# A change to a kernel

A Trainium2 kernel in Tile for eight cores. Each change is traced through the code before it is run; then its result is given, and at the end why.

## The inputs

From the reference program:

~~~python
kernel_name = 'mk_hybrid_d1_jaxref_r4_8af4b9'
~~~

The reference program's inputs, by name, type and shape, before any split over the cores:

~~~text
L0_attn_a_x: bfloat16 [16, 512, 256]
L0_attn_a_w_qkv: bfloat16 [768, 256]
L0_attn_a_w_out: bfloat16 [256, 256]
L0_attn_a_b_out: bfloat16 [256]
L0_attn_b_Wk: bfloat16 [256, 256]
L0_attn_b_bk: bfloat16 [256]
L0_attn_b_gk: bfloat16 [256]
L0_attn_b_betak: bfloat16 [256]
L0_attn_b_Wq: bfloat16 [256, 256]
L0_attn_b_bq: bfloat16 [256]
L0_attn_b_gq: bfloat16 [256]
L0_attn_b_betaq: bfloat16 [256]
L0_attn_b_Wv: bfloat16 [256, 256]
L0_attn_b_bv: bfloat16 [256]
L0_attn_b_gv: bfloat16 [256]
L0_attn_b_betav: bfloat16 [256]
L0_ffn_router_w: bfloat16 [256, 8]
L0_ffn_w1: bfloat16 [256, 1024]
L0_ffn_b1: bfloat16 [1024]
L0_ffn_w2: bfloat16 [1024, 256]
L0_ffn_b2: bfloat16 [256]
~~~

## The kernel

This version passes the check below. Parts that the changes do not touch are left out, as marked.

~~~python
import concourse.bass as bass
import concourse.tile as tile
from concourse import mybir
from concourse.masks import make_identity
from concourse.libnrt import PhysicalAddress, get_dma_mask_from_physical, logical_to_physical_core_id
from contextlib import ExitStack
BF = mybir.dt.bfloat16
F32 = mybir.dt.float32
ACT = mybir.ActivationFunctionType
ALU = mybir.AluOpType
AX = mybir.AxisListType
ENG = mybir.EngineType
P = 128
B = 2
T = 4
D = 256
F = 1024
EPS = 1e-5
HOPS = {"PE": {"PE": 0, "ACT": 197, "DVE": 197, "POOL": 197}, "ACT": {"PE": 215, "ACT": 143, "DVE": 150, "POOL": 170},
        "DVE": {"PE": 207, "ACT": 130, "DVE": 128, "POOL": 155}, "POOL": {"PE": 150, "ACT": 80, "DVE": 75, "POOL": 103}}
HOP = 190
TICK = 3413.3
COLD, WARM, HELD = 0.834, 0.417, 0.513
BUSY = 3060
WINDOW = 20
RELU_ON_ACT = ("ek00", "eq11", "ek11", "eq00", "ek10")
SPLIT = ("m0", "o0", "o1")
PATIENCE = 0
LEAD = {"a": 6800, "m": -500, "b": 9000, "o": -100}
CAPS = {"pkq": 5}
ENGINES = ("PE", "ACT", "DVE", "POOL")
TUNE = {"a0.at": 539, "a0.den": 1828, "a0.e": 2908, "a0.e1": -4624, "a0.k": 3243, "a0.ksbd": 4603, "a0.kvbd": 4252,
        "a0.mv": -1095, "a0.pd": -453, "a0.pk": -203, "a0.pkv": 2800, "a0.pn": -2868, "a0.pq": -5848, "a0.pt": -969,
        "a0.pv": 694, "a0.rl": -2969, "a0.rs": 741, "a0.st": 3481, "a0.xT": -1532, "a0.z": 5128, "a1.at": -286,
        "a1.den": -384, "a1.k": 1107, "a1.ksbd": -231, "a1.kvbd": 1634, "a1.mv": -3134, "a1.pd": -3319, "a1.pk": 1127,
        "a1.pn": -109, "a1.po": 1659, "a1.pq": 1012, "a1.pt": -451, "a1.rl": -3524, "a1.rs": -1800, "a1.st": 3612,
        "a1.x1": 4051, "a1.xT": -762, "a1.z": 206, "b0.k1": 2719, "b0.kq": 164, "b0.mv": 1767, "b0.nm": 2394, "b0.p1":
        -2014, "b0.pT": 1102, "b0.pr": 4113, "b0.pre": 1851, "b0.pss": 821, "b0.pt": -2341, "b0.ptp": -665, "b0.rb":
        -856, "b0.ri": 5184, "b0.rs": 1756, "b0.rv": 114, "b0.sq": -189, "b0.st": -5879, "b0.vb": -305, "b0.x3": 1993,
        "b0.xT": 3918, "b0.xn": 2067, "b1.k1": -131, "b1.mv": -3192, "b1.p1": 5338, "b1.pT": 608, "b1.pav": -426,
        "b1.pkq": -1635, "b1.pr": 4493, "b1.pre": 2544, "b1.psc": 1098, "b1.pss": -1440, "b1.pt": 1595, "b1.ptp": 619,
        "b1.pvb": 902, "b1.rb": 1350, "b1.ri": 2204, "b1.rs": -4305, "b1.rv": 1199, "b1.ss": 475, "b1.vb": -2922,
        "b1.x3": 2629, "b1.xT": -1925, "b1.xn": 2781, "b3c": -2, "bmean": -3656, "bsum": 2459, "cv1": -1463, "cv3":
        -3648, "gkq": 2729, "ld": 1301, "m0.dl": -1828, "m0.hT": 413, "m0.mv": 2810, "m0.pt": -3430, "m0.pw": 175,
        "m0.py": 1842, "m0.rs": 5897, "m0.sb2": -4036, "m0.sc": -2084, "m0.st": -1976, "m0.th": 1153, "m0.top": -256,
        "m0.xT": 1399, "m0.xn": 249, "m0.xs": 3430, "m1.dl": -404, "m1.mv": -5813, "m1.ph": -732, "m1.pw": 2375,
        "m1.py": -1202, "m1.rs": 2224, "m1.sb2": -445, "m1.sc": -1676, "m1.top": -257, "m1.x2": 246, "m1.xn": -3139,
        "m1.xs": 2015, "o0.dl": 2886, "o0.pr": -26, "o0.pt": -2264, "o0.pw": -6643, "o0.py": 446, "o0.rs": 3984,
        "o0.sb2": 1986, "o0.sc": -768, "o0.send": 249, "o0.st": -3472, "o0.th": 1937, "o0.top": -2728, "o0.x2": -4795,
        "o0.xT": 1272, "o0.xn": -818, "o1.dl": -501, "o1.ph": -749, "o1.pw": -1578, "o1.py": 1169, "o1.rs": -2266,
        "o1.sb2": 1448, "o1.sc": 2992, "o1.send": 542, "o1.st": -1824, "o1.th": 1378, "o1.top": -2626, "o1.x2": -2734,
        "o1.xT": -2156, "o1.xs": 913, "pto": -569, "ptw": 69, "pv1": 5412, "pv3": 137, "wc": -1660, "wmean": -658,
        "wqT": 3739, "wsum": -3316}
FILL = True
def input_shard_spec():
    return {"L0_attn_a_x": (("core_a", "core_b", "hbm"), None, None)}
class Plan:
    def __init__(self, banks):
        self.ops, self.writer, self.banks = [], {}, banks
        self.avail = {}
    def op(self, eng, fn, r=(), w=(), set=None, bias=0):
        o = dict(eng=eng, fn=fn, r=list(r), w=list(w), set=set, bias=bias, id=len(self.ops))
        tok = (o["w"] or [("send",)])[0]
        o["kind"] = tok[1] if tok[0] == "ps" else tok[0]
        o["deps"] = sorted({self.writer[t] for t in (*r, *w) if t in self.writer})
        o["t0"] = max([self.avail.get(t, 0) for t in r] + [0])
        for t in w:
            self.writer[t] = o["id"]
        self.ops.append(o)
        return o
    def order(self):
        ops, n = self.ops, len(self.ops)
        succ = [[] for _ in ops]
        for o in ops:
            for d in o["deps"]:
                succ[d].append(o["id"])
        indeg = [len(o["deps"]) for o in ops]
        cp = [0.0] * n
        for i in reversed(range(n)):
            cp[i] = min(c * (HELD if e == "PE" else 1) for e, c in ops[i]["eng"].items()) + max([cp[s] + HOP for s in succ[i]] + [0])
        prio = [cp[i] + ops[i]["bias"] + TUNE.get(ops[i]["kind"], 0) for i in range(n)]
        left = {}
        for o in ops:
            for t in {*o["r"], *o["w"]}:
                if t[0] == "ps":
                    left[t] = left.get(t, 0) + 1
        live, release = set(), []
        end, where = [0.0] * n, [None] * n
        free = dict.fromkeys(ENGINES, 0.0)
        table = None
        waiting = {i for i in range(n) if not indeg[i]}
        out = []
        def dep_ready(o, e):
            r = o["t0"]
            for d in o["deps"]:
                r = max(r, end[d] + HOPS[where[d]][e])
            return r
        def bank_at(o):
            new = [x for x in o["w"] if x[0] == "ps" and x not in live]
            if not new:
                return 0.0
            at, name = 0.0, new[0][1]
            if name in CAPS:
                held = [x for x in live if x[1] == name]
                if len(held) >= CAPS[name]:
                    gone = sorted(t for t, x in release if x[1] == name)
                    if len(gone) < len(held) - CAPS[name] + 1:
                        return None
                    at = gone[len(held) - CAPS[name]]
            need = len(live) + 1 - self.banks
            if need > 0:
                if len(release) < need:
                    return None
                at = max(at, release[need - 1][0] + HOP)
            return at
        cols = {}
        def hot(k):
            streak = 0
            while cols.get(k - 1 - streak, 0) >= BUSY:
                streak += 1
            return streak
        def stream(s, c, book):
            t = s
            while c > 0:
                k = int(t // TICK)
                h = hot(k)
                rate = COLD if not h else WARM if h == 1 else HELD
                fit = min(c, ((k + 1) * TICK - t) / rate + 0.1)
                if book:
                    cols[k] = cols.get(k, 0) + fit
                t, c = t + fit * rate, c - fit
            return t - s
        while waiting:
            release.sort()
            cand, best = [], None
            for i in waiting:
                o = ops[i]
                at = bank_at(o)
                if at is None:
                    continue
                for e, c in o["eng"].items():
                    s, wait = max(dep_ready(o, e), free[e], at), 0
                    if e == "ACT" and o["set"] and o["set"] != table:
                        c, wait = c + 1283, PATIENCE
                    if e == "PE":
                        c = c * HELD
                    cand.append((s + wait, s, c, i, e))
                    best = s + wait if best is None else min(best, s + wait)
            assert best is not None, "PSUM banks deadlock"
            due = {e: sorted((-prio[i], c) for w, s, c, i, e2 in cand
                             if e2 == e and len(ops[i]["eng"]) == 1 and s <= best + 400) for e in ENGINES}
            def backlog(i, e):
                return sum(c for p, c in due[e] if -p > prio[i])
            finish = {}
            for w, s, c, i, e in cand:
                if len(ops[i]["eng"]) > 1:
                    finish[i] = min(finish.get(i, 1e18), w + c + backlog(i, e))
            near = [x for x in cand if x[0] <= best + WINDOW]
            fit = [x for x in near if x[3] not in finish or x[0] + x[2] + backlog(x[3], x[4]) <= finish[x[3]]]
            w, s, c, i, e = max(fit or near, key=lambda x: (prio[x[3]], -x[1]))
            o = ops[i]
            if e == "ACT" and o["set"] and o["set"] != table:
                table = o["set"]
                out.append((s, s + 1283, "ACT", table))
            for x in o["w"]:
                if x[0] == "ps" and x not in live:
                    for q in [q for q in release if q[0] <= s]:
                        live.discard(q[1])
                        release.remove(q)
                    live.add(x)
                    assert len(live) <= self.banks
            if e == "PE":
                while FILL and s - free["PE"] > 250:
                    k = int(free["PE"] // TICK)
                    if cols.get(k, 0) >= BUSY + 200 or stream(free["PE"], 256, False) > s - free["PE"] - 100:
                        free["PE"] = min(s, (k + 1) * TICK + 0.1)
                        continue
                    out.append((free["PE"], free["PE"], "PE", "fill"))
                    free["PE"] += stream(free["PE"], 256, True)
                c = stream(s, o["eng"]["PE"], True)
            end[i], where[i], free[e] = s + c, e, s + c
            out.append((s, s + c, e, i))
            waiting.discard(i)
            for x in {*o["r"], *o["w"]}:
                if x[0] == "ps":
                    left[x] -= 1
                    if not left[x]:
                        release.append((s + c, x))
            for q in succ[i]:
                indeg[q] -= 1
                if not indeg[q]:
                    waiting.add(q)
        self.makespan, self.timeline = max(end), out
        return out
    def emit(self, load_table, fill):
        for _, _, e, i in self.order():
            if i == "fill":
                fill()
            elif isinstance(i, str):
                load_table(i)
            else:
                self.ops[i]["fn"](e)
def kernel(tc, ins, outs):
    nc = tc.nc
    I = {k.removeprefix("L0_"): v for k, v in ins.items()}
    out = outs[0]
    V, S, G, PE = nc.vector, nc.scalar, nc.gpsimd, nc.tensor
    SETS = {"E": "natural_log_exp_and_others", "G": "gelu_apprx_tanh_and_others"}
    with ExitStack() as es:
        const = es.enter_context(tc.tile_pool(name="const", bufs=1))
        psum = es.enter_context(tc.tile_pool(name="psum", bufs=7, space=bass.MemoryType.PSUM))
        idle_pool = es.enter_context(tc.tile_pool(name="idle", bufs=1, space=bass.MemoryType.PSUM))
        idle = idle_pool.tile([P, 512], F32, name="idle")
        class Late:
            def __init__(self, make):
                self.make, self.t = make, None
            def __call__(self):
                if self.t is None:
                    self.t = self.make()
                return self.t
        count = [0]
        def bank(name):
            count[0] += 1
            tok = ("ps", name, count[0])
            return Late(lambda: psum.tile([P, 512], F32, tag="mm", name=name)), tok
        def tbank(name):
            count[0] += 1
            tok = ("ps", name, count[0])
            return Late(lambda: psum.tile([P, 1024], BF, tag="mm", name=name)), tok
        def sb(shape, dtype, name, tag=None):
            return Late(lambda: const.tile(shape, dtype, tag=tag or name, name=name))
        PIECES = ((0, 0, 2), (0, 2, 2), (1, 0, 2), (1, 2, 1), (1, 3, 1))
        land = [const.tile([P, 7, n * D], BF, name=f"land{i}") for i, (_, _, n) in enumerate(PIECES)]
        cc = es.enter_context(tc.collective(replica_groups=[list(range(8))], shared_outs=[l[:] for l in land],
                                            sems=len(PIECES) + 1))
        sent = cc.sems[-1]
        ov = out[:, :, :].rearrange("(r b) (t p) c -> p r b t c", r=8, p=P)
        def route(arm, rank):
            lead = arm.logical - arm.logical % 8
            src = logical_to_physical_core_id(lead + rank, arm.node_id_4, trn_type="TRN2")
            dst = logical_to_physical_core_id(lead, arm.node_id_4, trn_type="TRN2")
            return PhysicalAddress.from_phys(dst, node_id=arm.node_id_4), get_dma_mask_from_physical(src, dst)
        finals = []
        def deliver(i, x):
            b, t0, n = PIECES[i]
            if t0 == 0:
                finals.append(x[:])
            for arm in tc.SwitchCoreId([ENG.Pool, ENG.SP], n=256):
                rank = arm.logical % 8
                if rank:
                    to, mask = route(arm, rank)
                    cc.remote_dma(land[i][:, rank - 1, :], x[:, t0:t0 + n, :].rearrange("p t c -> p (t c)"),
                                  remote_sem=cc.sems[i], pid=to.pnc, routing_id=to.rid, dma_engine_mask=mask,
                                  local_sem=sent)
                    if i == len(PIECES) - 1:
                        cc.wait_inc(sent, len(PIECES) * mask.bit_count(), block_collective=True,
                                    acquire_for_writing=list(finals))
                    continue
                nc.sync.dma_start(out=ov[:, 0, b, t0:t0 + n], in_=x[:, t0:t0 + n, :])
                cc.wait_entry_barrier(synchronizes=[land[i][:]])
                cc.wait_inc(cc.sems[i], sum(route(arm, r)[1].bit_count() for r in range(1, 8)), acquire=[land[i][:]])
                if n == 1:
                    nc.sync.dma_start(out=ov[:, 1:8, b, t0], in_=land[i][:])
                    continue
                for r in range(1, 8):
                    nc.sync.dma_start(out=ov[:, r, b, t0:t0 + n],
                                      in_=land[i][:, r - 1, :].rearrange("p (t c) -> p t c", t=n))
        plan = Plan(banks=7)
        op, avail = plan.op, plan.avail
        x_t = [const.tile([P, T, D], BF, name=f"x{b}") for b in range(B)]
        wq_nat = const.tile([P, 6, D], BF, name="wq_nat")
        wo_nat = const.tile([P, 2, D], BF, name="wo_nat")
        w1 = const.tile([P, 2, F], BF, name="w1")
        w2 = const.tile([P, 8, D], BF, name="w2")
        rw = const.tile([P, 2, 8], BF, name="rw")
        wr = const.tile([P, 2, 3, D], BF, name="wr")
# ... lines 277 to 290 left out
        ident = const.tile([P, P], BF, name="ident")
        make_identity(nc, ident[:])
        rows = const.tile([P, 4, D], BF, name="rows")
        R_BO, R_GV, R_BV, R_B2 = range(4)
        vec = const.tile([16, P], BF, name="vec")
        b3 = const.tile([3, D], BF, name="b3")
        mask = const.tile([P, 8, 16], F32, name="mask")
        ones_row = const.tile([1, P], BF, name="ones_row")
        mhalf = const.tile([P, T], F32, name="mhalf")
        eps_c = const.tile([P, 1], F32, name="eps_c")
        avg = const.tile([P, P], BF, name="avg")
        va = [const.tile([P, T, 2, 129], BF, name=f"va{b}") for b in range(B)]
        vb = [const.tile([P, T, 258], BF, name=f"vb{b}") for b in range(B)]
        filler = const.tile([P, 256], BF, name="filler")
# ... lines 305 to 308 left out
        for b in range(B):
            V.memset(va[b][:, :, :, 128:129], 1.0)
            V.memset(vb[b][:, :, 256:258], 1.0)
        V.memset(avg[:], 1.0 / D)
        V.memset(ones_row[:], 1.0)
        G.dma_start(out=rows[:, R_BO, :], in_=I["attn_a_b_out"][:].partition_broadcast(P))
        G.affine_select(out=mask[:], in_=mask[:], compare_op=ALU.is_ge, fill=0.0, base=0,
                        pattern=[[-16, 8], [0, 16]], channel_multiplier=1)
        G.affine_select(out=mask[:], in_=mask[:], compare_op=ALU.is_ge, fill=0.0, base=15,
                        pattern=[[16, 8], [0, 16]], channel_multiplier=-1)
        avail[("start",)] = 3000
        def pool_load(n, dst, src):
            op({"POOL": 520}, lambda e: G.dma_start(out=dst, in_=src), r=[("start",)], w=[("ld", n)], bias=-60000)
            op({"POOL": 0}, lambda e: None, r=[("ld", n)], w=[(n,)], bias=-1e9) if False else None
        pool_load("b1", vec[0:8, :], I["ffn_b1"][:].rearrange("(r c) -> r c", c=P))
        pool_load("b2", rows[:, R_B2, :], I["ffn_b2"][:].partition_broadcast(P))
        for i, n in enumerate(("gk", "gq", "betak")):
# ... lines 326 to 331 left out
        wqT = const.tile([P, 2, 768], BF, name="wqT")
        woT = const.tile([P, 2, D], BF, name="woT")
        cvec = const.tile([P, 20], F32, name="cvec")
        gkq = const.tile([P, 2], F32, name="gkq")
        bkq = const.tile([P, 2], F32, name="bkq")
        wc = const.tile([P, 2, 3, D], BF, name="wc")
        b3c = const.tile([3, D], BF, name="b3c")
        def copy_op(cols, dst, src, r, w, act=True):
            eng = {"DVE": 64 + cols * 0.52}
            if act:
                eng["ACT"] = 51 + cols * 0.833
            op(eng, lambda e: (S.copy if e == "ACT" else V.tensor_copy)(dst(), src()), r=r, w=w)
        for j in range(2):
            pt, tk = tbank("ptw")
            def f(e, j=j, pt=pt):
                for i in range(6):
                    PE.transpose(pt()[:, i * P:(i + 1) * P], wq_nat[:, i, j * P:(j + 1) * P], ident[:])
# ... lines 349 to 351 left out
        def f(e):
            for j in range(2):
                for i in range(2):
                    PE.transpose(pt_o()[:, j * D + i * P:j * D + (i + 1) * P], wo_nat[:, i, j * P:(j + 1) * P], ident[:])
        op({"PE": 512}, f, r=[("wo",)], w=[tk_o], bias=-10000)
        copy_op(512, lambda: woT[:].rearrange("p a b -> p (a b)"), lambda: pt_o()[:, 0:512], r=[tk_o], w=[("woT",)])
        def prep():
# ... lines 359 to 361 left out
            op({"DVE": 75}, lambda e: V.tensor_copy(cvec[:, 0:14], pv()[:, 0:14]), r=[tk], w=[("cv1",)])
            s, m = const.tile([P, 6], F32, name="wsum"), const.tile([P, 6], F32, name="wmean")
# ... lines 364 to 366 left out
                op({"DVE": 870}, lambda e, h=h: V.tensor_reduce(s[:, 3 * h:3 * h + 3], wv6[:, 3 * h:3 * h + 3, :],
                                                                axis=AX.X, op=ALU.add),
                   r=[("wr",)], w=[("wsum", h)], bias=-10000)
            op({"DVE": 75}, lambda e: V.tensor_scalar(m[:], s[:], 1.0 / D, None, op0=ALU.mult),
               r=[("wsum", 0), ("wsum", 1)], w=[("wmean",)], bias=-10000)
            for j in range(2):
                op({"POOL": 1420}, lambda e, j=j: G.tensor_tensor(
                    wc[:, j], wr[:, j], m[:, 3 * j:3 * j + 3].unsqueeze(2).to_broadcast([P, 3, D]), op=ALU.subtract),
                   r=[("wmean",)], w=[("wc", j, i) for i in range(3)])
            sbt, mb = const.tile([3, 1], F32, name="bsum"), const.tile([3, 1], F32, name="bmean")
            op({"DVE": 335}, lambda e: V.tensor_reduce(sbt[:], b3[:], axis=AX.X, op=ALU.add),
               r=[("late",), ("ld", "bv"), ("ld", "bk"), ("ld", "bq")], w=[("bsum",)])
            op({"DVE": 70}, lambda e: V.tensor_scalar(mb[:], sbt[:], 1.0 / D, None, op0=ALU.mult),
               r=[("bsum",)], w=[("bmean",)])
            op({"DVE": 200}, lambda e: V.tensor_scalar(b3c[:], b3[:], mb[:, 0:1], None, op0=ALU.subtract),
               r=[("bmean",)], w=[("b3c",)])
            pv3, tk3 = tbank("pv3")
            def f(e):
                for j in range(2):
                    PE.transpose(pv3()[:, 4 * j:4 * j + 3], b3c[:, j * P:(j + 1) * P], ident[0:3, 0:3])
            op({"PE": 40}, f, r=[("b3c",)], w=[tk3])
            op({"DVE": 75}, lambda e: V.tensor_copy(cvec[:, 14:20].rearrange("p (j i) -> p j i", j=2),
                                                    pv3()[:, 0:8].rearrange("p (j i) -> p j i", j=2)[:, :, 0:3]),
               r=[tk3], w=[("cv3",)])
            op({"DVE": 70}, lambda e: V.tensor_tensor(gkq[:], cvec[:, 8:10], cvec[:, 10:12], op=ALU.mult),
               r=[("cv1",)], w=[("gkq",)])
            op({"DVE": 70}, lambda e: V.tensor_tensor(bkq[:], cvec[:, 12:14], cvec[:, 10:12], op=ALU.mult),
               r=[("cv1",)], w=[("bkq",)])
        prep()
        def rstd(dst, src, n, cost, r, w, name, scale=1.0, pool=False):
            l = sb([P, n], F32, name)
            def f(e):
                if e == "POOL":
                    G.tensor_scalar(l()[:], src(), EPS, None, op0=ALU.add)
                    G.tensor_tensor(dst(), l()[:], mhalf[:, 0:n], op=ALU.pow)
                else:
                    S.activation(l()[:], src(), ACT.Ln, bias=eps_c[:, 0:1], scale=scale)
                    S.activation(dst(), l()[:], ACT.Exp, scale=-0.5)
            op({"ACT": 2 * cost + 93 + 140, **({"POOL": 950} if pool else {})}, f, r=r, w=w, set="E")
        def layernorm(b, stage, x, xtok):
# ... lines 407 to 422 left out
                    op({"DVE": 256, "POOL": 1189}, lambda e, t=t: (G if e == "POOL" else V).tensor_scalar(
                        xn()[:, t, :], x()[:, t, :], mv()[:, t, 0:1], rs()[:, t:t + 1],
                        op0=ALU.subtract, op1=ALU.mult),
                       r=[("rs", u, h), xtok(t)], w=[("xn", u, t)])
            return xn, (lambda t: ("xn", u, t))
        def transpose_tok(b, u, xn, xtok):
            xT = sb([P, 2, T * P], BF, f"xT{u}", tag=f"xT{b}")
            for h in range(2):
                pt, tk = tbank("pt")
                def f(e, h=h, pt=pt):
                    for i in range(2):
                        for j in range(2):
                            PE.transpose(pt()[:, j * D + i * P:j * D + (i + 1) * P],
                                         xn()[:, 2 * h + i, j * P:(j + 1) * P], ident[:])
# ... lines 437 to 440 left out
        def flat(ap):
            return ap.rearrange("p a b -> p (a b)")
        def attn_a(b, x, xtok):
# ... lines 444 to 448 left out
                op({"POOL": 1105}, lambda e, h=h: G.tensor_tensor(
                    xb()[:, 2 * h:2 * h + 2, :], x()[:, 2 * h:2 * h + 2, :],
                    rows[:, R_BO:R_BO + 1, :].to_broadcast([P, 2, D]), op=ALU.add),
                   r=[xtok(2 * h), xtok(2 * h + 1), ("start",)], w=[("xb", b, h)])
# ... lines 453 to 459 left out
                    op({"DVE": 202}, lambda e: V.tensor_scalar(ev()[:], ev()[:], 1.0, None, op0=ALU.min),
                       r=[("e", name)], w=[("e1", name)])
                    op({"DVE": 335}, lambda e: V.tensor_tensor(dst(), rl()[:], ev()[:], op=ALU.add),
                       r=[("rl", name), ("e1", name)], w=w)
                    return
                op({"DVE": 202}, lambda e: V.tensor_scalar(ev()[:], ev()[:], 1.0, None, op0=ALU.min),
                   r=[("e", name)], w=[("e1", name)])
                op({"DVE": 602}, lambda e: V.scalar_tensor_tensor(dst(), in0=ps()[:], scalar=1.0, in1=ev()[:],
                                                                  op0=ALU.add, op1=ALU.max),
                   r=[tk, ("e1", name)], w=w)
# ... lines 470 to 473 left out
                    def f(e, ps=ps, lo=lo, h=h):
                        for i in range(2):
                            t = 2 * h + i
                            for j in range(2):
                                PE.matmul(ps()[:, i * D:(i + 1) * D], lhsT=xT()[:, j, t * P:(t + 1) * P],
                                          rhs=wqT[:, j, lo:lo + D], start=(j == 0), stop=(j == 1))
# ... lines 480 to 483 left out
            for m in range(2):
                pq, tkq = bank("pq")
                def f(e, m=m, pq=pq):
                    for j in range(2):
                        PE.matmul(pq()[:], lhsT=wqT[:, j, m * P:(m + 1) * P], rhs=xT()[:, j, :],
                                  start=(j == 0), stop=(j == 1))
# ... lines 490 to 492 left out
            def f(e):
                for g in range(2):
                    for t in range(T):
                        PE.matmul(pkv()[:, g * 129:(g + 1) * 129], lhsT=k()[:, t, g * P:(g + 1) * P],
                                  rhs=va[b][:, t, g, :], start=(t == 0), stop=(t == T - 1))
# ... lines 498 to 500 left out
            op({"DVE": 90}, lambda e: V.tensor_tensor(
                ksbd()[:], pkv()[:, 0:258].rearrange("p (g c) -> p g c", g=2)[:, :, 128:129].to_broadcast([P, 2, 8]),
                mask[:, :, 0].unsqueeze(1).to_broadcast([P, 2, 8]), op=ALU.mult), r=[tkkv, ("start",)], w=[("ksbd", b)])
            op({"DVE": 331}, lambda e: V.tensor_tensor(
                kvbd()[:], pkv()[:, 0:258].rearrange("p (g c) -> p g c", g=2)[:, :, 0:128],
                mask[:].rearrange("p h m -> p (h m)").unsqueeze(1).to_broadcast([P, 2, 128]), op=ALU.mult),
               r=[tkkv], w=[("kvbd", b)])
            pd, tkd = bank("pd")
            def f(e):
                for t in range(T):
                    for g in range(2):
                        PE.matmul(pd()[:, t * 16 + g * 8:t * 16 + g * 8 + 8], lhsT=qT()[:, g, t * P:(t + 1) * P],
                                  rhs=ksbd()[:, g, :], start=True, stop=True)
            op({"PE": 300}, f, r=[("qT", b, 0), ("qT", b, 1), ("ksbd", b)], w=[tkd])
            z = sb([P, 64], F32, f"z{b}")
            op({"DVE": 131}, lambda e: V.tensor_scalar(z()[:], pd()[:, 0:64], 1e-6, None, op0=ALU.add),
               r=[tkd], w=[("den", b)])
            op({"DVE": 470}, lambda e: V.reciprocal(z()[:], z()[:]), r=[("den", b)], w=[("z", b)])
            at = sb([P, T, D], BF, f"at{b}", tag=f"s3{b}")
            for h in range(2):
                pn, tkn = bank("pn")
                def f(e, h=h, pn=pn):
                    for i in range(2):
                        t = 2 * h + i
                        for g in range(2):
                            PE.matmul(pn()[:, i * D + g * P:i * D + (g + 1) * P], lhsT=qT()[:, g, t * P:(t + 1) * P],
                                      rhs=kvbd()[:, g, :], start=True, stop=True)
                op({"PE": 512}, f, r=[("qT", b, 0), ("qT", b, 1), ("kvbd", b)], w=[tkn])
                op({"DVE": 602}, lambda e, h=h, pn=pn: V.tensor_tensor(
                    at()[:, 2 * h:2 * h + 2, :].rearrange("p u (h m) -> p (u h) m", m=16),
                    pn()[:].rearrange("p (a m) -> p a m", m=16),
                    z()[:, 32 * h:32 * h + 32].unsqueeze(2).to_broadcast([P, 32, 16]), op=ALU.mult),
                   r=[tkn, ("z", b)], w=[("at", b, 2 * h), ("at", b, 2 * h + 1)])
            aT, atok = transpose_tok(b, f"at{b}", at, lambda t: ("at", b, t))
            x1 = sb([P, T, D], BF, f"x1{b}")
            for h in range(2):
                po, tko = bank("po")
                def f(e, h=h, po=po):
                    for i in range(2):
                        t = 2 * h + i
                        for j in range(2):
                            PE.matmul(po()[:, i * D:(i + 1) * D], lhsT=aT()[:, j, t * P:(t + 1) * P], rhs=woT[:, j, :],
                                      start=(j == 0), stop=(j == 1))
                op({"PE": 1024}, f, r=[atok(h), ("woT",)], w=[tko])
                op({"DVE": 602}, lambda e, h=h, po=po: V.tensor_tensor(
                    flat(x1()[:, 2 * h:2 * h + 2, :]), po()[:], flat(xb()[:, 2 * h:2 * h + 2, :]), op=ALU.add),
                   r=[tko, ("xb", b, h)], w=[("x1", b, 2 * h), ("x1", b, 2 * h + 1)])
            return x1, (lambda t: ("x1", b, t))
        def ffn(b, tag, x, xtok):
# ... lines 550 to 553 left out
            def f(e):
                for t in range(T):
                    for j in range(2):
                        PE.matmul(pr()[:, t * 8:(t + 1) * 8], lhsT=xT()[:, j, t * P:(t + 1) * P], rhs=rw[:, j, :],
                                  start=(j == 0), stop=(j == 1))
# ... lines 559 to 566 left out
                op({"POOL": 154}, lambda e, i=i: G.tensor_tensor(dl()[:, i, :], top()[:, :, i], top()[:, :, 1 - i],
                                                                 op=ALU.subtract), r=tops, w=[("dl", u, i)])
            op({"ACT": 60}, lambda e: S.activation(dl()[:], dl()[:], ACT.Tanh, scale=0.5),
               r=[("dl", u, 0), ("dl", u, 1)], w=[("th", u)], set="G")
            op({"POOL": 157}, lambda e: G.tensor_scalar(dl()[:], dl()[:], 0.5, 0.5, op0=ALU.mult, op1=ALU.add),
               r=[("th", u)], w=[("pw", u)])
            op({"POOL": 148}, lambda e: G.tensor_tensor(sc()[:], dl()[:, 0, :], dl()[:, 1, :], op=ALU.add),
               r=[("pw", u)], w=[("sc", u)])
# ... lines 575 to 587 left out
            for part in parts:
# ... lines 589 to 591 left out
                for f_ in range(8):
                    ph, tkh = bank("ph")
                    def f(e, f_=f_, ph=ph, lo=lo, hi=hi, n=n):
                        for j in range(2):
                            PE.matmul(ph()[:, 0:n], lhsT=w1[:, j, f_ * P:(f_ + 1) * P], rhs=xT()[:, j, lo:hi],
                                      start=(j == 0), stop=(j == 1))
# ... lines 598 to 601 left out
                for h in range(part[0] // 2, part[-1] // 2 + 1):
                    py, tky = bank("py")
                    for i in range(2):
                        t = 2 * h + i
                        def f(e, t=t, i=i, py=py):
                            for f_ in range(8):
                                PE.matmul(py()[:, i * D:(i + 1) * D], lhsT=hT()[:, f_, t * P:(t + 1) * P],
                                          rhs=w2[:, f_, :], start=(f_ == 0), stop=(f_ == 7))
                        op({"PE": 2048}, f, r=[("hT", u, k, part[0]) for k in range(8)] + [("w2",)], w=[tky])
                    for i in range(2):
                        t = 2 * h + i
                        op({"DVE": 396}, lambda e, t=t, i=i, py=py: V.scalar_tensor_tensor(
                            x2()[:, t, :], in0=py()[:, i * D:(i + 1) * D], scalar=sc()[:, t:t + 1], in1=xs()[:, t, :],
                            op0=ALU.mult, op1=ALU.add), r=[tky, ("sc", u), ("xs", u, h)], w=[("x2", u, t)])
                        for k, (pb, t0, n_) in enumerate(PIECES):
                            if tag == "o" and pb == b and t0 + n_ == t + 1:
                                op({"POOL": 60}, lambda e, k=k: deliver(k, x2()),
                                   r=[("x2", u, t0 + q) for q in range(n_)])
            return x2, (lambda t: ("x2", u, t))
        def attn_b(b, x, xtok):
            u = f"b{b}"
            xn, ntok = layernorm(b, "b", x, xtok)
            xT, ttok = transpose_tok(b, u, xn, ntok)
            pre = sb([P, T, D], BF, f"pre{b}", tag=f"res{b}")
            for h in range(2):
                sl = slice(2 * h, 2 * h + 2)
                op({"POOL": 1105}, lambda e, sl=sl: G.tensor_tensor(pre()[:, sl, :], x()[:, sl, :], xn()[:, sl, :], op=ALU.add),
                   r=[xtok(2 * h), xtok(2 * h + 1), ntok(2 * h), ntok(2 * h + 1)], w=[("p1", b, h)])
                op({"POOL": 1105}, lambda e, sl=sl: G.tensor_tensor(
                    pre()[:, sl, :], pre()[:, sl, :], rows[:, R_BV:R_BV + 1, :].to_broadcast([P, 2, D]), op=ALU.add),
                   r=[("p1", b, h), ("ld", "betav")], w=[("pre", b, h)])
            kq = sb([P, 2, 2, 512], BF, f"kq{b}")
            for i in range(2):
# ... lines 635 to 640 left out
                    def f(e, i=i, m=m, ps=ps):
                        for j in range(2):
                            PE.matmul(ps()[:], lhsT=wc[:, j, i, m * P:(m + 1) * P], rhs=xT()[:, j, :],
                                      start=(j == 0), stop=(j == 1))
# ... lines 645 to 648 left out
                pss, tks = bank("pss")
                def f(e, pss=pss, sq=sq):
                    for m in range(2):
                        PE.matmul(pss()[:], lhsT=avg[:], rhs=sq()[:, m, :], start=(m == 0), stop=(m == 1))
                op({"PE": 1024}, f, r=[("sq", b, i, 0), ("sq", b, i, 1)], w=[tks])
                rstd(lambda rb=rb: rb()[:], lambda pss=pss: pss()[:], 512, 478, [tks], [("rb", b, i)], f"lb{b}{i}")
                for m in range(2):
# ... lines 656 to 662 left out
                    op({"DVE": 663}, lambda e, m=m, ps=ps, rb=rb, k1=k1: V.scalar_tensor_tensor(
                        k1()[:], in0=ps()[:], scalar=cvec[:, 15 + 3 * m:16 + 3 * m], in1=rb()[:],
                        op0=ALU.add, op1=ALU.mult), r=[tk, ("rb", b, 0), ("cv3",)], w=[("k1", b, m)])
                    def f(e, m=m, k1=k1):
                        if e == "ACT":
                            S.activation(kq()[:, 0, m, :], k1()[:], ACT.Identity, bias=bkq[:, m:m + 1], scale=gkq[:, m:m + 1])
                        else:
                            V.tensor_scalar(kq()[:, 0, m, :], k1()[:], gkq[:, m:m + 1], bkq[:, m:m + 1],
                                            op0=ALU.mult, op1=ALU.add)
                    op({"DVE": 452, "ACT": 664}, f, r=[("k1", b, m), ("gkq",), ("bkq",)], w=[("kq", b, 0, m)])
            for h in range(2):
                pv, tkv = bank("pvb")
                def f(e, h=h, pv=pv):
                    for i in range(2):
                        t = 2 * h + i
                        for j in range(2):
                            PE.matmul(pv()[:, i * D:(i + 1) * D], lhsT=xT()[:, j, t * P:(t + 1) * P], rhs=wc[:, j, 2, :],
                                      start=(j == 0), stop=False)
                        PE.matmul(pv()[:, i * D:(i + 1) * D], lhsT=ones_row[:], rhs=b3c[0:1, :], start=False, stop=True)
# ... lines 682 to 697 left out
            for h in range(2):
# ... lines 699 to 702 left out
                    def f(e, t=t, ps=ps):
                        for j in range(2):
                            PE.matmul(ps()[:], lhsT=kq()[:, 0, j, t * P:(t + 1) * P], rhs=kq()[:, 1, j, :],
                                      start=(j == 0), stop=(j == 1))
# ... lines 707 to 714 left out
                for i in range(2):
                    def f(e, i=i, pt=pt, pr=pr):
                        for L in range(T):
                            PE.transpose(pt()[:, i * 512 + L * P:i * 512 + (L + 1) * P], pr()[:, i, L * P:(L + 1) * P],
                                         ident[:])
# ... lines 720 to 723 left out
                for i in range(2):
                    t = 2 * h + i
                    pav, tka = bank("pav")
                    def f(e, i=i, pav=pav, pT=pT):
                        for L in range(T):
                            PE.matmul(pav()[:, 0:257], lhsT=pT()[:, i, L, :], rhs=vb[b][:, L, 0:257],
                                      start=(L == 0), stop=(L == T - 1))
# ... lines 731 to 736 left out
            return x3, (lambda t: ("x3", b, t))
        def lead(stage, b, fn, *args):
            first = len(plan.ops)
            got = fn(b, *args)
            for o in plan.ops[first:]:
                o["bias"] += LEAD[stage] * (b == 0)
                o["kind"] = f"{stage}{b}.{o['kind']}"
            return got
# ... lines 745 to 751 left out
        for b in range(B):
            cur[b] = lead("o", b, ffn, "o", *cur[b])
        def fill():
            PE.matmul(idle[:, 0:256], lhsT=ident[:], rhs=filler[:], start=True, stop=True)
        with tc.manual_schedule(engines={ENG.PE, ENG.Activation, ENG.DVE, ENG.Pool}):
            plan.emit(lambda name: S.preload_act_table_set(SETS[name]), fill)
        print("planned", plan.makespan)
~~~

## The check

Each version is built for the chip and then run in the instruction-level simulator with its race detector on. The run must end, and the outputs must be finite and agree with the reference within bounds. A version can fail by a data race, a semaphore race, a deadlock, NaN or inf, wrong values, a read of memory that it has not written, or a refusal by the build. The simulator fills memory that was never written with NaN and refuses most reads of bytes that still belong to an earlier tile. Tile gives a tile its slot at its first write; tiles of one tag take their slots in the order in which the code first writes them, while other ready work may be reordered; a deadlock over slots is found when the kernel is built.

## Change 1, to the kernel above

~~~diff
--- before.py
+++ after.py
@@ -16,42 +16,40 @@
 D = 256
 F = 1024
 EPS = 1e-5
-HOPS = {"PE": {"PE": 0, "ACT": 197, "DVE": 197, "POOL": 197}, "ACT": {"PE": 215, "ACT": 143, "DVE": 150, "POOL": 170},
-        "DVE": {"PE": 207, "ACT": 130, "DVE": 128, "POOL": 155}, "POOL": {"PE": 150, "ACT": 80, "DVE": 75, "POOL": 103}}
-HOP = 190
-TICK = 3413.3
-COLD, WARM, HELD = 0.834, 0.417, 0.513
-BUSY = 3060
-WINDOW = 20
 RELU_ON_ACT = ("ek00", "eq11", "ek11", "eq00", "ek10")
 SPLIT = ("m0", "o0", "o1")
-PATIENCE = 0
 LEAD = {"a": 6800, "m": -500, "b": 9000, "o": -100}
 CAPS = {"pkq": 5}
 ENGINES = ("PE", "ACT", "DVE", "POOL")
-TUNE = {"a0.at": 539, "a0.den": 1828, "a0.e": 2908, "a0.e1": -4624, "a0.k": 3243, "a0.ksbd": 4603, "a0.kvbd": 4252,
-        "a0.mv": -1095, "a0.pd": -453, "a0.pk": -203, "a0.pkv": 2800, "a0.pn": -2868, "a0.pq": -5848, "a0.pt": -969,
-        "a0.pv": 694, "a0.rl": -2969, "a0.rs": 741, "a0.st": 3481, "a0.xT": -1532, "a0.z": 5128, "a1.at": -286,
-        "a1.den": -384, "a1.k": 1107, "a1.ksbd": -231, "a1.kvbd": 1634, "a1.mv": -3134, "a1.pd": -3319, "a1.pk": 1127,
-        "a1.pn": -109, "a1.po": 1659, "a1.pq": 1012, "a1.pt": -451, "a1.rl": -3524, "a1.rs": -1800, "a1.st": 3612,
-        "a1.x1": 4051, "a1.xT": -762, "a1.z": 206, "b0.k1": 2719, "b0.kq": 164, "b0.mv": 1767, "b0.nm": 2394, "b0.p1":
-        -2014, "b0.pT": 1102, "b0.pr": 4113, "b0.pre": 1851, "b0.pss": 821, "b0.pt": -2341, "b0.ptp": -665, "b0.rb":
-        -856, "b0.ri": 5184, "b0.rs": 1756, "b0.rv": 114, "b0.sq": -189, "b0.st": -5879, "b0.vb": -305, "b0.x3": 1993,
-        "b0.xT": 3918, "b0.xn": 2067, "b1.k1": -131, "b1.mv": -3192, "b1.p1": 5338, "b1.pT": 608, "b1.pav": -426,
-        "b1.pkq": -1635, "b1.pr": 4493, "b1.pre": 2544, "b1.psc": 1098, "b1.pss": -1440, "b1.pt": 1595, "b1.ptp": 619,
-        "b1.pvb": 902, "b1.rb": 1350, "b1.ri": 2204, "b1.rs": -4305, "b1.rv": 1199, "b1.ss": 475, "b1.vb": -2922,
-        "b1.x3": 2629, "b1.xT": -1925, "b1.xn": 2781, "b3c": -2, "bmean": -3656, "bsum": 2459, "cv1": -1463, "cv3":
-        -3648, "gkq": 2729, "ld": 1301, "m0.dl": -1828, "m0.hT": 413, "m0.mv": 2810, "m0.pt": -3430, "m0.pw": 175,
-        "m0.py": 1842, "m0.rs": 5897, "m0.sb2": -4036, "m0.sc": -2084, "m0.st": -1976, "m0.th": 1153, "m0.top": -256,
-        "m0.xT": 1399, "m0.xn": 249, "m0.xs": 3430, "m1.dl": -404, "m1.mv": -5813, "m1.ph": -732, "m1.pw": 2375,
-        "m1.py": -1202, "m1.rs": 2224, "m1.sb2": -445, "m1.sc": -1676, "m1.top": -257, "m1.x2": 246, "m1.xn": -3139,
-        "m1.xs": 2015, "o0.dl": 2886, "o0.pr": -26, "o0.pt": -2264, "o0.pw": -6643, "o0.py": 446, "o0.rs": 3984,
-        "o0.sb2": 1986, "o0.sc": -768, "o0.send": 249, "o0.st": -3472, "o0.th": 1937, "o0.top": -2728, "o0.x2": -4795,
-        "o0.xT": 1272, "o0.xn": -818, "o1.dl": -501, "o1.ph": -749, "o1.pw": -1578, "o1.py": 1169, "o1.rs": -2266,
-        "o1.sb2": 1448, "o1.sc": 2992, "o1.send": 542, "o1.st": -1824, "o1.th": 1378, "o1.top": -2626, "o1.x2": -2734,
-        "o1.xT": -2156, "o1.xs": 913, "pto": -569, "ptw": 69, "pv1": 5412, "pv3": 137, "wc": -1660, "wmean": -658,
-        "wqT": 3739, "wsum": -3316}
-FILL = True
+SCHEDULE = (
+    "122 130 11 158 126 134 23 162 150 -2 137 -1 -1 -1 -1 -1 -1 -1 -1 -1 -1 -1 -1 -1 -1 -1 -1 -1 40 31 154 48 19 "
+    "398 195 54 -1 -1 -1 56 165 142 45 146 174 7 176 170 362 435 181 184 370 189 366 402 -1 200 374 390 377 27 62 "
+    "204 394 209 15 386 252 226 405 383 232 218 213 410 414 228 261 222 439 424 257 78 416 237 272 266 429 199 242 "
+    "74 277 -1 -1 -1 472 249 468 246 35 493 39 282 421 82 288 270 87 481 286 440 477 294 444 94 453 298 300 91 486 "
+    "512 449 98 306 490 465 312 310 320 521 496 458 3 326 517 501 64 462 336 70 318 532 341 118 526 328 538 542 352 "
+    "333 530 506 358 -1 344 102 642 104 634 646 110 638 350 649 510 659 606 -1 -1 -1 -1 -1 -1 -1 -1 -1 -1 -1 544 "
+    "654 564 614 556 668 550 610 618 554 621 674 627 562 -1 836 868 630 820 -3 841 570 572 860 578 660 580 114 666 "
+    "588 865 586 780 825 594 732 873 596 737 894 764 785 602 748 769 772 788 898 753 902 756 777 922 740 793 906 "
+    "812 930 911 844 745 926 934 852 761 828 857 676 939 914 796 849 694 682 918 833 686 690 817 946 699 948 703 "
+    "942 800 705 954 711 715 727 956 876 962 719 1036 731 1020 1041 1028 1025 723 964 1060 1033 982 970 974 978 "
+    "1068 1065 987 806 991 1044 993 1073 810 999 1052 1118 1003 1049 1007 1126 1076 1122 1057 1130 880 1015 1081 -2 "
+    "1133 1100 886 1011 890 1146 1104 1154 1019 1150 1158 1138 1161 1142 1084 1191 1170 1166 1110 1172 1114 1180 "
+    "1199 1177 1088 1474 1186 1482 1195 1478 1204 1486 1094 1489 1212 1098 1209 1203 1498 1252 1494 1217 1446 1244 "
+    "1454 1257 1527 1220 1450 1458 1249 1508 1276 1225 1514 1463 1628 1531 1281 1470 1260 1230 1285 1637 1238 1467 "
+    "1289 -1 1300 1633 1234 1265 1242 1519 1500 1298 1506 1305 1274 1641 -1 -1 -1 -1 -1 1580 1523 1309 1294 1572 "
+    "1585 1646 1532 1270 1313 1604 1577 1318 1650 1537 1324 1322 1609 1588 1330 1613 1336 1593 1342 1617 1602 -1 -1 "
+    "-1 1540 1345 1622 1545 1396 1626 1384 1333 1598 1548 1390 1348 1553 1352 1402 1358 1405 1566 1372 1393 1558 "
+    "1360 1569 1408 1378 1366 1412 1382 1561 1370 1782 1417 -1 -1 -1 -1 1712 1774 1786 1724 1778 1718 1789 1664 "
+    "1730 1799 1721 1652 1794 1733 1420 1670 1736 1658 1828 1673 1740 1834 1432 1661 1426 1746 1940 1932 1438 1430 "
+    "1676 -3 1945 1916 1442 1948 1802 1956 1760 1810 1806 1814 1953 1680 1766 1819 1748 1921 1770 1937 1908 1686 "
+    "1900 1961 1823 1924 1754 1913 1826 1688 1758 1905 2106 1700 1929 1694 2098 1836 2110 1964 1706 2102 1698 1841 "
+    "2115 1710 2070 2000 2078 1844 2016 2005 2074 1850 1992 2082 2122 2021 1984 2087 1858 2118 1968 1997 1862 1854 "
+    "1989 1867 2094 1871 2090 2032 1873 2024 1879 2037 1883 2132 1887 2124 2029 2138 2040 2008 2130 2045 2320 1895 "
+    "2328 2013 2244 2325 2236 2249 2048 1891 2241 2333 2252 1899 2212 1974 2257 2140 1978 2228 2217 2052 2150 2146 "
+    "2233 2154 2158 1983 2167 2163 2169 2196 2175 2062 2204 2179 2201 2220 2058 2183 2304 2209 2296 2225 2280 2309 "
+    "2312 2067 2191 2260 2285 2317 2301 2187 2264 2195 2288 2270 2336 2293 2274 2341 2279 -1 -1 -1 -1 -1 2344 2348 "
+    "2354 2362 2359 2367 "
+)
 def input_shard_spec():
     return {"L0_attn_a_x": (("core_a", "core_b", "hbm"), None, None)}
 class Plan:
@@ -68,138 +66,19 @@
             self.writer[t] = o["id"]
         self.ops.append(o)
         return o
-    def order(self):
-        ops, n = self.ops, len(self.ops)
-        succ = [[] for _ in ops]
-        for o in ops:
-            for d in o["deps"]:
-                succ[d].append(o["id"])
-        indeg = [len(o["deps"]) for o in ops]
-        cp = [0.0] * n
-        for i in reversed(range(n)):
-            cp[i] = min(c * (HELD if e == "PE" else 1) for e, c in ops[i]["eng"].items()) + max([cp[s] + HOP for s in succ[i]] + [0])
-        prio = [cp[i] + ops[i]["bias"] + TUNE.get(ops[i]["kind"], 0) for i in range(n)]
-        left = {}
-        for o in ops:
-            for t in {*o["r"], *o["w"]}:
-                if t[0] == "ps":
-                    left[t] = left.get(t, 0) + 1
-        live, release = set(), []
-        end, where = [0.0] * n, [None] * n
-        free = dict.fromkeys(ENGINES, 0.0)
-        table = None
-        waiting = {i for i in range(n) if not indeg[i]}
-        out = []
-        def dep_ready(o, e):
-            r = o["t0"]
-            for d in o["deps"]:
-                r = max(r, end[d] + HOPS[where[d]][e])
-            return r
-        def bank_at(o):
-            new = [x for x in o["w"] if x[0] == "ps" and x not in live]
-            if not new:
-                return 0.0
-            at, name = 0.0, new[0][1]
-            if name in CAPS:
-                held = [x for x in live if x[1] == name]
-                if len(held) >= CAPS[name]:
-                    gone = sorted(t for t, x in release if x[1] == name)
-                    if len(gone) < len(held) - CAPS[name] + 1:
-                        return None
-                    at = gone[len(held) - CAPS[name]]
-            need = len(live) + 1 - self.banks
-            if need > 0:
-                if len(release) < need:
-                    return None
-                at = max(at, release[need - 1][0] + HOP)
-            return at
-        cols = {}
-        def hot(k):
-            streak = 0
-            while cols.get(k - 1 - streak, 0) >= BUSY:
-                streak += 1
-            return streak
-        def stream(s, c, book):
-            t = s
-            while c > 0:
-                k = int(t // TICK)
-                h = hot(k)
-                rate = COLD if not h else WARM if h == 1 else HELD
-                fit = min(c, ((k + 1) * TICK - t) / rate + 0.1)
-                if book:
-                    cols[k] = cols.get(k, 0) + fit
-                t, c = t + fit * rate, c - fit
-            return t - s
-        while waiting:
-            release.sort()
-            cand, best = [], None
-            for i in waiting:
-                o = ops[i]
-                at = bank_at(o)
-                if at is None:
-                    continue
-                for e, c in o["eng"].items():
-                    s, wait = max(dep_ready(o, e), free[e], at), 0
-                    if e == "ACT" and o["set"] and o["set"] != table:
-                        c, wait = c + 1283, PATIENCE
-                    if e == "PE":
-                        c = c * HELD
-                    cand.append((s + wait, s, c, i, e))
-                    best = s + wait if best is None else min(best, s + wait)
-            assert best is not None, "PSUM banks deadlock"
-            due = {e: sorted((-prio[i], c) for w, s, c, i, e2 in cand
-                             if e2 == e and len(ops[i]["eng"]) == 1 and s <= best + 400) for e in ENGINES}
-            def backlog(i, e):
-                return sum(c for p, c in due[e] if -p > prio[i])
-            finish = {}
-            for w, s, c, i, e in cand:
-                if len(ops[i]["eng"]) > 1:
-                    finish[i] = min(finish.get(i, 1e18), w + c + backlog(i, e))
-            near = [x for x in cand if x[0] <= best + WINDOW]
-            fit = [x for x in near if x[3] not in finish or x[0] + x[2] + backlog(x[3], x[4]) <= finish[x[3]]]
-            w, s, c, i, e = max(fit or near, key=lambda x: (prio[x[3]], -x[1]))
-            o = ops[i]
-            if e == "ACT" and o["set"] and o["set"] != table:
-                table = o["set"]
-                out.append((s, s + 1283, "ACT", table))
-            for x in o["w"]:
-                if x[0] == "ps" and x not in live:
-                    for q in [q for q in release if q[0] <= s]:
-                        live.discard(q[1])
-                        release.remove(q)
-                    live.add(x)
-                    assert len(live) <= self.banks
-            if e == "PE":
-                while FILL and s - free["PE"] > 250:
-                    k = int(free["PE"] // TICK)
-                    if cols.get(k, 0) >= BUSY + 200 or stream(free["PE"], 256, False) > s - free["PE"] - 100:
-                        free["PE"] = min(s, (k + 1) * TICK + 0.1)
-                        continue
-                    out.append((free["PE"], free["PE"], "PE", "fill"))
-                    free["PE"] += stream(free["PE"], 256, True)
-                c = stream(s, o["eng"]["PE"], True)
-            end[i], where[i], free[e] = s + c, e, s + c
-            out.append((s, s + c, e, i))
-            waiting.discard(i)
-            for x in {*o["r"], *o["w"]}:
-                if x[0] == "ps":
-                    left[x] -= 1
-                    if not left[x]:
-                        release.append((s + c, x))
-            for q in succ[i]:
-                indeg[q] -= 1
-                if not indeg[q]:
-                    waiting.add(q)
-        self.makespan, self.timeline = max(end), out
-        return out
     def emit(self, load_table, fill):
-        for _, _, e, i in self.order():
-            if i == "fill":
+        done = set()
+        for code in map(int, SCHEDULE.split()):
+            if code == -1:
                 fill()
-            elif isinstance(i, str):
-                load_table(i)
+            elif code < 0:
+                load_table("EG"[-2 - code])
             else:
-                self.ops[i]["fn"](e)
+                o = self.ops[code // 4]
+                assert done.issuperset(o["deps"])
+                done.add(o["id"])
+                o["fn"](ENGINES[code % 4])
+        assert len(done) == len(self.ops)
 def kernel(tc, ins, outs):
     nc = tc.nc
     I = {k.removeprefix("L0_"): v for k, v in ins.items()}
@@ -319,7 +198,6 @@
         avail[("start",)] = 3000
         def pool_load(n, dst, src):
             op({"POOL": 520}, lambda e: G.dma_start(out=dst, in_=src), r=[("start",)], w=[("ld", n)], bias=-60000)
-            op({"POOL": 0}, lambda e: None, r=[("ld", n)], w=[(n,)], bias=-1e9) if False else None
         pool_load("b1", vec[0:8, :], I["ffn_b1"][:].rearrange("(r c) -> r c", c=P))
         pool_load("b2", rows[:, R_B2, :], I["ffn_b2"][:].partition_broadcast(P))
         for i, n in enumerate(("gk", "gq", "betak")):
@@ -616,7 +494,7 @@
                         for k, (pb, t0, n_) in enumerate(PIECES):
                             if tag == "o" and pb == b and t0 + n_ == t + 1:
                                 op({"POOL": 60}, lambda e, k=k: deliver(k, x2()),
-                                   r=[("x2", u, t0 + q) for q in range(n_)])
+                                   r=[("x2", u, t0 + q) for q in range(n_)] + [("sent", k - 1)], w=[("sent", k)])
             return x2, (lambda t: ("x2", u, t))
         def attn_b(b, x, xtok):
             u = f"b{b}"
@@ -755,4 +633,3 @@
             PE.matmul(idle[:, 0:256], lhsT=ident[:], rhs=filler[:], start=True, stop=True)
         with tc.manual_schedule(engines={ENG.PE, ENG.Activation, ENG.DVE, ENG.Pool}):
             plan.emit(lambda name: S.preload_act_table_set(SETS[name]), fill)
-        print("planned", plan.makespan)
~~~

### Trace

1. The hunks, in order.
 - Hunk 1 drops the timing constants, `TUNE` and `FILL`, and adds `SCHEDULE`, a list of integers: `4*id + engine`, -1 fill, -2/-3 table loads.
 - Hunk 2 drops `order()`; `emit` now replays `SCHEDULE`. It touches the issue order on all engines, hence the 7 `mm` PSUM slots, the tagged SBUF slots and the table loads.
 - Hunk 3 drops one dead line in `pool_load`.
 - Hunk 4 adds `("sent", k-1)` as a read and `("sent", k)` as a write of each deliver op.
 - Hunk 5 drops the `print`.

2. Names. `HOPS`, `HOP`, `TICK`, `COLD`, `WARM`, `HELD`, `BUSY`, `WINDOW`, `PATIENCE`, `TUNE` and `FILL` were read only in `order()`, as far as the printed lines show. `LEAD` is still read in `lead`, and `ENGINES` in `emit`. The `set` parameter belongs to `op`, so `done = set()` in `emit` is the builtin. `"EG"[-2 - code]` gives E for -2 and G for -3. Each decodes properly.

3. Do the ids still match? The dropped `op(...) if False else None` never ran, so no id shifts. The last codes are 2344 (586, PE), 2348 (587, PE), 2354 (588, DVE), 2362 (590, DVE), 2359 (589, POOL), 2367 (591, POOL). The code of `ffn` ends with py, py, x2 t=2, deliver 3, x2 t=3, deliver 4: the engines agree, and 592 ops fit. Before that 2260, 2264, 2270, 2274, 2279 are py, py, x2, x2, deliver 2. For o0, 1964, 1968, 1974, 1978, 1983 end with deliver 0, and 2048, 2052, 2058, 2062, 2067 with deliver 1. The start is also regular: 3, 7, 11, ... 39 are ten POOL loads, 40 and 48 the two `ptw` transposes, 56 `pto`, and 30 to 89 attn_a of batch 0.

4. Does the list obey the dependencies? `assert done.issuperset(o["deps"])` would stop the build otherwise. Samples: 75 `pd` (300) follows 73 `ksbd` (294) and both qT halves, 67 (270) and 71 (286); 86 `po` (344) follows 83 (333); 26 `pv3` (104) follows 25 (102). In b0, 307 `k1` (1230) follows 306 `rb` (1225) and 27 (110). `gkq` and `bkq` (114, 118) precede 1234. These hold. Real hazards between the emitted instructions are still synchronised by Tile from the accesses, since only the issue order is manual.

5. The new tokens. Deliver 0 reads `("sent", -1)`, which has no writer, so `if t in self.writer` drops it. Delivers 1 to 4 depend on the one before. Emission is 1983, 2067, 2279, 2359, 2367, i.e. 0, 1, 2, 3, 4. The last arm's `wait_inc(sent, len(PIECES) * mask.bit_count(), ...)` is met when `i == 4` is emitted, after all five sends, and `finals` then holds x2 of both batches (pieces 0 and 2). `cc.sems[i]` stays one per piece. The order that this wait needs is now enforced rather than left to the planner.

6. PSUM slots. `psum` has 7 bufs of tag `mm`; the removed planner counted live banks, the new code does not. Does an 8th bank get its first write before an earlier one's last reader is emitted? Counting by hand:
 - Early part: 10, 12 (2 live), down to 1, then 14, 44, 46, 50, 51, 63. After 57 and 58 there are 3. 106, 104, 68 and the release of pq0 bring it to 5 (pk1, pv1, 104, 106, 68). 107 releases one, 118 gives 5, 62 releases, 117 gives 5, 61 releases. Peak 5.
 - Middle of a0/a1: pkv 72, pd 75, pn 78 and 80, pq 124 and 128: at most 5. All are gone by 127 (510).
 - m0/m1: a few ph banks, two `pn`, a `po`; py 199 opens while 203, 207, 169 and 211 are live, giving 5. Peak 5.

7. The tight stretch is b0 with b1. Live `pkq` 301, 303, 311, 313 = 4. 1220 `pss` 5, 1508 (`pt` of b1) 6, 1276 (`pvb`) 7. Then 1225 reads `pss` (6), 1514 copies `pt` (5), 1628 gives 6, 1260 gives 7, 1230 releases 301 (6), 1238 releases 303 (5). 1300 gives 6, 1265 releases, 1500 gives 6, 1506 and 1274 bring 4.
 Next 1580, then 1294 releases 319; 1572, 1532, 1270 releases 311; 1604 gives 6, 1650 releases 407, 1324 gives 6, 1322 releases 325. 1588 gives 6, 1336 gives 7, 1593 releases, 1602 releases. 1540 gives 6, and 1396 and 1384 interleave with 1345, 1626, 1333. If the ACT op 336 (1345) is the last reader of its score bank, the count stays at 6; even if not, 1396 would be the 7th, 1626 releases one, and 1384 is the 7th again. The maximum is 7, equal to `bufs=7`.
 The late part (b1's second half, o0, o1) stays at 6 or below: after 1760 there are 6, 1953 releases, 1748 gives 6. No eighth bank opens.

8. `CAPS = {"pkq": 5}` is now dead. Four `pkq` of b0 coexist, and b1's 393, 395, 383 open only after 307, 309 and 318, so it is not exceeded.

9. Tagged SBUF slots: `xT{u}` uses `tag=f"xT{b}"`, one buffer, and the plan has no dependency for it. Question: does a later stage's first copy precede an earlier stage's last reader? aT of batch 0 is read by `po` 88 (352) and 86 (344); m0's first xT copy is 674, later. For batch 1, `po` is 588 and 596; m1's first copy is 954. m0's last ph is 828 and its `pr` 676; b0's copies are 1177, 1186. m1's ph codes end with 1076; b1's first copy is 1514. b0's xT readers are pkq and pvb, all emitted by 1300; o0's first copy is 1834. b1's last is 1604 or 1540; o1's copies are 2130, 2138. All hold.

10. `pre` has tag `res{b}`. Its first writes for b0 are 1191, 1199, after m0's last x2 (886, 890). The last read of `pre` in b0 comes with x3, ended at 1442; o0's POOL codes after the router (1887 on) come later. What else shares `res` and `s3` stands partly in left-out lines of attn_a and attn_b, as do the tags of the score tiles in attn_b. b1 emits the first ACT write of its other score half (1673) before 1740, the second transposing read of the earlier half. Were both halves one slot, 1673 would have to wait for that read; the printed lines do not show such a sharing, so no finding rests on it.

11. Activation tables. -2 precedes the `rstd` 34. -3 stands before the first gelu-stage ACT op 841, and after 621 and attn_a's ACT exponentials. While G is loaded, m1's `rstd` are 911 and 939, on POOL. -2 returns after 1081, the last hT op, and before 1133. The second -3 follows 1661, 1673, 1721, 1733; later `rstd` are 1819, 2087, 2115, all POOL. The sets match the functions, and the Trainium skill's warning that a function missing from the active set gives silent wrong results is not met.

12. Fills write only `idle[:, 0:256]` from `ident` and `filler`, which were set up outside the plan; their number does not affect results.

13. Weighing. The code of the ops is unchanged; the change is a recorded order and engine for each op, with assertions. The riskiest part is the unguarded slot order, closed for PSUM by the count that peaks at 7 against `bufs=7`, and for `xT` by step 9. The remaining doubt is an unseen tag or a slipped code in the middle of the list. The forecast is that the version passes.

Verdict before the run: it passes the check (chance of passing: 88 in 100).

### Result

The version passed the check.

## Why change 1 passed

A near version deadlocked:

~~~text
concourse.bass_interp.DeadlockException: Deadlock detected!
 Core 5 deadlocked waiting for Sem128 (Pool_sequencer_88), sem=3 is_ge 5 in instruction I-19279
 Core 5 deadlocked waiting for Sem97 (barrier_Pool_Activation_PE_DVE_SP_release), sem=0 is_ge 1 in instruction I-16494
~~~

From that version to this one:

~~~diff
--- before.py
+++ after.py
@@ -23,31 +23,31 @@
 ENGINES = ("PE", "ACT", "DVE", "POOL")
 SCHEDULE = (
-    "130 122 11 150 134 126 3 154 158 -2 137 -1 -1 -1 -1 -1 -1 -1 -1 -1 -1 -1 -1 -1 -1 -1 -1 -1 40 31 162 48 46 199 "
-    "398 -1 -1 -1 56 370 165 143 146 61 374 174 170 53 390 184 402 39 362 176 189 394 366 435 182 405 -1 -1 -1 228 "
-    "377 414 200 410 35 237 386 204 382 19 209 242 424 246 7 213 272 429 15 218 416 74 232 225 439 421 468 222 277 "
-    "252 250 27 78 481 440 195 257 444 282 261 82 266 288 286 91 465 512 294 449 270 64 496 298 517 70 300 458 87 "
-    "521 312 118 114 306 320 526 501 310 472 453 530 23 326 493 477 94 336 462 98 341 486 506 490 -1 -1 -1 -1 -1 "
-    "352 510 532 358 538 542 544 642 564 634 556 646 550 638 318 649 554 655 -1 -1 -1 -1 -1 -1 328 658 333 570 562 "
-    "-1 -1 -1 -1 344 580 102 668 350 585 104 572 110 673 606 -1 596 614 577 610 828 618 602 812 621 588 -3 833 626 "
-    "631 844 930 820 594 868 860 934 922 660 825 902 836 865 926 666 852 939 849 906 894 -1 676 841 732 690 817 898 "
-    "740 682 694 911 946 764 857 686 756 942 873 788 761 956 699 914 876 703 769 919 962 705 793 737 748 745 780 "
-    "711 753 948 715 772 727 785 954 880 777 719 1076 1052 731 1081 1020 1057 964 796 723 1025 978 970 982 886 974 "
-    "890 800 987 1146 991 993 1154 999 1150 1158 1036 1003 810 1163 1060 806 1041 1126 1028 1007 1065 1166 1170 "
-    "1068 1118 1033 1180 1199 1130 1122 1044 1073 1186 1300 1049 1015 -2 1133 1100 1203 1104 1019 1305 1138 1309 "
-    "1142 1084 1313 1191 1114 1322 1172 1088 1482 1177 1011 1318 1486 1110 1204 1195 1474 1252 1098 1209 1478 1212 "
-    "1094 1257 1491 1454 1244 1217 1446 1276 1458 1450 1249 1494 1463 1498 1220 1281 1508 1285 1527 1470 1225 1514 "
-    "-1 -1 -1 1628 1467 1289 1230 1260 1637 1633 1298 1531 -1 1500 1265 1238 1506 1519 1242 1641 -1 -1 -1 -1 -1 -1 "
-    "-1 1532 1274 1233 1540 1523 1270 1537 1572 1545 1580 1650 1646 1396 1577 1294 1548 1585 1402 1384 1553 1390 "
-    "1405 1566 1588 1393 1324 1558 1569 1336 1330 1593 1408 1412 1342 1604 1418 1345 1598 1432 1333 1602 1420 1609 "
-    "1613 1348 1438 1426 1352 1442 1561 1430 1617 1810 -1 -1 -1 -1 1724 1802 1357 1664 1814 1626 1806 1712 1730 "
-    "1817 1360 1670 1733 1823 1372 1718 1673 1652 1366 1826 1721 1370 -1 1836 1658 1736 1841 1740 1378 1622 1661 "
-    "1984 1382 2040 1745 1774 1992 2032 1782 1676 1778 1680 1786 -3 1997 1791 1760 1686 1748 1766 1794 1700 1798 "
-    "1989 1754 1770 1688 2045 1706 2037 1758 1828 2000 1710 1833 2016 1694 2098 2024 2005 2008 1698 1940 2021 2078 "
-    "1900 2013 2070 1948 2029 1956 2082 2102 2074 1905 1844 2106 1924 2087 1850 1961 2048 1862 2110 1858 1854 1929 "
-    "1953 1871 2090 1867 1945 2052 2115 2094 1873 1879 2122 2124 1883 2118 1916 1895 2129 1932 2132 1921 1908 2138 "
-    "2236 1937 1887 2212 1913 2336 2241 2140 1964 2341 1899 2154 2146 2150 2158 2217 2252 1891 2244 2058 2257 2288 "
-    "2062 2204 2249 1968 2293 2067 2163 2209 2167 2169 2175 2196 1974 2179 2220 2201 2183 2228 1978 2304 2225 2328 "
-    "2233 2280 1983 2333 2191 2296 2260 2285 2301 2187 2309 2264 2195 2312 2270 2320 2317 2274 2325 2279 -1 -1 -1 "
-    "-1 -1 2344 2348 2362 2354 2367 2359 "
+    "122 130 11 158 126 134 23 162 150 -2 137 -1 -1 -1 -1 -1 -1 -1 -1 -1 -1 -1 -1 -1 -1 -1 -1 -1 40 31 154 48 19 "
+    "398 195 54 -1 -1 -1 56 165 142 45 146 174 7 176 170 362 435 181 184 370 189 366 402 -1 200 374 390 377 27 62 "
+    "204 394 209 15 386 252 226 405 383 232 218 213 410 414 228 261 222 439 424 257 78 416 237 272 266 429 199 242 "
+    "74 277 -1 -1 -1 472 249 468 246 35 493 39 282 421 82 288 270 87 481 286 440 477 294 444 94 453 298 300 91 486 "
+    "512 449 98 306 490 465 312 310 320 521 496 458 3 326 517 501 64 462 336 70 318 532 341 118 526 328 538 542 352 "
+    "333 530 506 358 -1 344 102 642 104 634 646 110 638 350 649 510 659 606 -1 -1 -1 -1 -1 -1 -1 -1 -1 -1 -1 544 "
+    "654 564 614 556 668 550 610 618 554 621 674 627 562 -1 836 868 630 820 -3 841 570 572 860 578 660 580 114 666 "
+    "588 865 586 780 825 594 732 873 596 737 894 764 785 602 748 769 772 788 898 753 902 756 777 922 740 793 906 "
+    "812 930 911 844 745 926 934 852 761 828 857 676 939 914 796 849 694 682 918 833 686 690 817 946 699 948 703 "
+    "942 800 705 954 711 715 727 956 876 962 719 1036 731 1020 1041 1028 1025 723 964 1060 1033 982 970 974 978 "
+    "1068 1065 987 806 991 1044 993 1073 810 999 1052 1118 1003 1049 1007 1126 1076 1122 1057 1130 880 1015 1081 -2 "
+    "1133 1100 886 1011 890 1146 1104 1154 1019 1150 1158 1138 1161 1142 1084 1191 1170 1166 1110 1172 1114 1180 "
+    "1199 1177 1088 1474 1186 1482 1195 1478 1204 1486 1094 1489 1212 1098 1209 1203 1498 1252 1494 1217 1446 1244 "
+    "1454 1257 1527 1220 1450 1458 1249 1508 1276 1225 1514 1463 1628 1531 1281 1470 1260 1230 1285 1637 1238 1467 "
+    "1289 -1 1300 1633 1234 1265 1242 1519 1500 1298 1506 1305 1274 1641 -1 -1 -1 -1 -1 1580 1523 1309 1294 1572 "
+    "1585 1646 1532 1270 1313 1604 1577 1318 1650 1537 1324 1322 1609 1588 1330 1613 1336 1593 1342 1617 1602 -1 -1 "
+    "-1 1540 1345 1622 1545 1396 1626 1384 1333 1598 1548 1390 1348 1553 1352 1402 1358 1405 1566 1372 1393 1558 "
+    "1360 1569 1408 1378 1366 1412 1382 1561 1370 1782 1417 -1 -1 -1 -1 1712 1774 1786 1724 1778 1718 1789 1664 "
+    "1730 1799 1721 1652 1794 1733 1420 1670 1736 1658 1828 1673 1740 1834 1432 1661 1426 1746 1940 1932 1438 1430 "
+    "1676 -3 1945 1916 1442 1948 1802 1956 1760 1810 1806 1814 1953 1680 1766 1819 1748 1921 1770 1937 1908 1686 "
+    "1900 1961 1823 1924 1754 1913 1826 1688 1758 1905 2106 1700 1929 1694 2098 1836 2110 1964 1706 2102 1698 1841 "
+    "2115 1710 2070 2000 2078 1844 2016 2005 2074 1850 1992 2082 2122 2021 1984 2087 1858 2118 1968 1997 1862 1854 "
+    "1989 1867 2094 1871 2090 2032 1873 2024 1879 2037 1883 2132 1887 2124 2029 2138 2040 2008 2130 2045 2320 1895 "
+    "2328 2013 2244 2325 2236 2249 2048 1891 2241 2333 2252 1899 2212 1974 2257 2140 1978 2228 2217 2052 2150 2146 "
+    "2233 2154 2158 1983 2167 2163 2169 2196 2175 2062 2204 2179 2201 2220 2058 2183 2304 2209 2296 2225 2280 2309 "
+    "2312 2067 2191 2260 2285 2317 2301 2187 2264 2195 2288 2270 2336 2293 2274 2341 2279 -1 -1 -1 -1 -1 2344 2348 "
+    "2354 2362 2359 2367 "
 )
 def input_shard_spec():
@@ -495,5 +495,5 @@
                             if tag == "o" and pb == b and t0 + n_ == t + 1:
                                 op({"POOL": 60}, lambda e, k=k: deliver(k, x2()),
-                                   r=[("x2", u, t0 + q) for q in range(n_)])
+                                   r=[("x2", u, t0 + q) for q in range(n_)] + [("sent", k - 1)], w=[("sent", k)])
             return x2, (lambda t: ("x2", u, t))
         def attn_b(b, x, xtok):
~~~

The easiest place to break was the closing wait on `sent`. Under `if i == len(PIECES) - 1:`, `deliver(4)` emits `cc.wait_inc(sent, len(PIECES) * mask.bit_count(), block_collective=True, ...)`. That total covers all five sends.

The deciding rule is the settled one for collectives: with `block_collective=True` the wait runs on Pool and holds this collective's later sends. All five sends must therefore be emitted before it.

The near version's list ends `2354 2367 2359`: 2367 is op 591 (`deliver(4)`) and 2359 is op 589 (`deliver(3)`). Piece 3's send stands behind a wait that needs it. The message fits a stalled Pool: on Core 5 an instruction waits for the semaphore `Pool_sequencer_88` to reach 5, and it stands at 3. The message does not name `sent`, nor does it show what that semaphore counts or why it stops at 3.

Here `+ [("sent", k - 1)], w=[("sent", k)]` makes each delivery depend on the one before, `assert done.issuperset(o["deps"])` rejects any other order, and the list emits 1983, 2067, 2279, 2359, 2367. The near version had the same assert but no `("sent", …)` dependency to check. The token guards the order; the new list supplies it. The kernel before the change had no token either: its planned order passed, but that order is not printed.

On a chip. No chip run of this version is shown, and a pass in the simulator leaves that open.

The trace in hindsight. The forecast was right. Step 5 decided it: tokens, emission order and the five-send total are all correct, though it does not say that `block_collective=True` holds later sends. Step 13 calls slot order the riskiest part, while the near version's run failed on send order.

Recounted and holding: the decoded tail, the `pkq` stretch peaking at 7, the `xT` order and the table loads. Steps 6, 7 and 10 rest partly on left-out lines for bank readers and tags. For this list, the pass settles that neither the `mm` slots nor the unseen tags block when the kernel is built, including the 1673 before 1740 case.

To carry over. When a planned order is replaced by a recorded list, decode where each collective send falls against the op that emits a `block_collective=True` wait on their total, and look for a dependency that forces every counted send ahead of it.
